# A change to a kernel

A Trainium2 kernel in raw Bass for eight cores. Each change is traced through the code before it is run; then its result is given, and at the end why.

## The inputs

The reference program's inputs, by name, type and shape, before any split over the cores:

~~~text
L0_attn_x: float32 [4, 4096, 1024]
L0_attn_qW: float32 [4, 256, 256]
L0_attn_qb: float32 [4, 256]
L0_attn_kW: float32 [4, 256, 256]
L0_attn_kb: float32 [4, 256]
L0_attn_vW: float32 [4, 256, 256]
L0_attn_vb: float32 [4, 256]
L0_attn_oW: float32 [4, 256, 256]
L0_attn_ob: float32 [4, 256]
L0_attn_J: float32 [1024]
L0_ffn_weight: float32 [1024, 1024]
L0_ffn_bias: float32 [1024]
L1_attn_Wq: float32 [1024, 1024]
L1_attn_bq: float32 [1024]
L1_attn_Wk: float32 [1024, 128]
L1_attn_bk: float32 [128]
L1_attn_Wv: float32 [1024, 128]
L1_attn_bv: float32 [128]
L1_attn_Wo: float32 [1024, 1024]
L1_attn_bo: float32 [1024]
L1_ffn_W_r: float32 [1024, 1024]
L1_ffn_W_k: float32 [1024, 1024]
L1_ffn_W_v: float32 [1024, 1024]
L1_ffn_mu_r: float32 [1024]
L1_ffn_mu_k: float32 [1024]
~~~

## The kernel

This version passes the check below. Parts that the changes do not touch are left out, as marked.

~~~python
import numpy as np
import ml_dtypes
import contextlib
import concourse.bass as bass
import concourse.mybir as mybir
from concourse.bass_utils import run_bass_kernel_spmd
F32 = mybir.dt.float32
BF16 = mybir.dt.bfloat16
F32R = mybir.dt.float32r
I32 = mybir.dt.int32
AF = mybir.ActivationFunctionType
ALU = mybir.AluOpType
AX = mybir.AxisListType
MAGIC = float(np.float32(1.5 * 2 ** 23))
D = 1024
SEQ = 4096
SPAN = 2176
NSL = SPAN // 128
QUAT_TAB = {
    (0, 0): (0, 1), (0, 1): (1, -1), (0, 2): (2, -1), (0, 3): (3, -1),
    (1, 0): (1, 1), (1, 1): (0, 1), (1, 2): (3, -1), (1, 3): (2, 1),
    (2, 0): (2, 1), (2, 1): (3, 1), (2, 2): (0, 1), (2, 3): (1, -1),
    (3, 0): (3, 1), (3, 1): (2, -1), (3, 2): (1, 1), (3, 3): (0, 1),
}
BIAS_SGN = np.array([[1, -1, -1, -1], [1, 1, 1, -1], [1, -1, 1, 1], [1, 1, -1, 1]],
                    np.float32)
TILES = [(2048, 128), (0, 512), (512, 512), (1024, 512), (1536, 512)]
NT = len(TILES)
STEPS = [(T, c, s) for T, (a, w) in enumerate(TILES) for c in range(8) for s in range(32 * w // 512)]
NST = len(STEPS)
SPP = [32 * w // 512 for a, w in TILES]
BASE = [sum(8 * SPP[t] for t in range(T)) for T in range(NT + 1)]
RING = 6
def q_tile(i):
    return (i + 1) % NT
def a_units():
    out = []
    for i in range(8):
        out += [("k", i, 0), ("k", i, 1), ("v", i, 0), ("v", i, 1)]
        if i < NT:
            out += [("q", i, 0), ("q", i, 1)]
    return out
def b_plan():
    plan = {e: {} for e in ("pe", "dve", "act", "pool", "sp")}
    def put(e, it, *what):
        plan[e].setdefault(it, []).append(what)
    def chunk(T, j, o, z, b):
        put("pool", o, "xb", T, j)
        for i in range(8):
# ... lines 50 to 69 left out
    B = BASE[1] + 134
# ... lines 71 to 78 left out
    for T in range(2, NT):
        B = BASE[T]
# ... lines 81 to 85 left out
    L = NT - 1
    B = BASE[L]
# ... lines 88 to 91 left out
    E = NST + 8
# ... lines 93 to 97 left out
    def prep(i, at):
        for n, e in enumerate(at):
            put("pe", e, "pre", *i, n)
            put("dve" if n == 1 else "act", e + 0.5, "prev", *i, n)
# ... lines 102 to 124 left out
    prep((1, -1), [E + 40 + 2.1 * n for n in range(10)])
    prep((2, -1), [E + 62.1 + 1.8 * n for n in range(10)])
    for j in range(4):
        e = E + 80 + 5 * j
        put("pe", e, "yt", L, j)
        put("act", e + 0.4, "yte", L, j)
        prep((3, j), [e + 0.5 + 0.45 * n for n in range(10)])
    for e in plan:
        plan[e] = {it: plan[e][it] for it in sorted(plan[e])}
    return plan
PAIR_AT = {"s": 0.0, "mx": 0.4, "ex": 1.38, "tp": 2.22, "pt": 2.93}
HALF_AT = {"pv": (10.29, 10.12), "na": (11.35, 10.59), "o": (13.86, 14.07), "z3": (14.17, 14.65),
           "r": (20.53, 19.33), "sga": (20.92, 21.67), "k": (22.42, 22.64), "relu": (23.77, 23.78),
           "sq": (24.72, 26.66), "v": (25.96, 24.89), "u": (25.64, 24.58)}
CHUNK_AT = {"resl": 4.9, "res": 6.08, "at": 11.44, "ate": 12.72, "st3": 14.91, "r3": 15.7, "n3": 15.16,
            "xt": 15.24, "xte": 16.27, "mix": 21.45, "sg1": 22.91, "sg2": 25.29, "z4": 29.48, "st4": 32.47,
            "r4": 34.6, "n4": 38.02, "st": 33.83}
ENGINE = {"pe": ("s", "tp", "pv", "at", "o", "xt", "r", "k", "v"),
          "dve": ("mx", "na", "z3", "st3", "n3", "u", "st4", "n4"),
          "act": ("ex", "ate", "r3", "xte", "sga", "sg1", "sg2", "relu", "r4"),
          "pool": ("resl", "res", "mix", "sq", "z4"), "sp": ("st",)}
def c_plan():
    plan = {}
    for e, names in ENGINE.items():
        seq = []
        for t in range(NSL):
            for name in names:
                if name in PAIR_AT:
                    seq += [(8 * t + p + PAIR_AT[name], name, t, p) for p in range(8)]
                elif name in HALF_AT:
                    seq += [(8 * t + HALF_AT[name][nh], name, t, nh) for nh in (0, 1)]
                else:
                    seq.append((8 * t + CHUNK_AT[name], name, t))
            seq += [(8 * t + p + PAIR_AT["pt"], "pt", t, p) for p in range(8) if e == ("act" if p % 2 else "dve")]
        plan[e] = [w[1:] for w in sorted(seq)]
    return plan
class Counts:
    def __init__(self, nc, stack, known):
        self.nc, self.stack, self.known = nc, stack, known
        self.handles, self.n, self.value = {}, {}, {}
    def handle(self, sem):
        if sem not in self.handles:
            self.handles[sem] = self.stack.enter_context(self.nc.semaphore("S_" + sem))
            self.n[sem] = 0
        return self.handles[sem]
    def up(self, sem, *key, by=1):
        h = self.handle(sem)
        self.n[sem] += by
        self.value[(sem,) + key] = self.n[sem]
        return h, by
    def at(self, sem, *key):
        if self.known and (sem,) + key not in self.known:
            raise KeyError((sem,) + key)
        return self.handle(sem), self.known.get((sem,) + key, 1)
def build_program(known):
    nc = bass.Bass("TRN2", target_bir_lowering=False)
    def din(name, shape, dt=F32):
        return nc.dram_tensor(name, shape, dt, kind="ExternalInput").ap()
    XF = din("XF", [D, SEQ])
    XST = din("XST", [SPAN, D])
    QW = din("QW", [4, 256, 256]); QB4 = din("QB4", [128, 8])
    KW = din("KW", [4, 256, 256]); KB4 = din("KB4", [128, 8])
    VW = din("VW", [4, 256, 256]); VBI = din("VBI", [1, D])
    OW = din("OW", [4, 256, 256]); OBI = din("OBI", [1, D])
    JV = din("JV", [128, 8])
    FW = din("FW", [D, D]); FB = din("FB", [1, D])
# ... lines 191 to 194 left out
    WRT = din("WRT", [D, D]); WKT = din("WKT", [D, D]); WVT = din("WVT", [D, D])
    MUR = din("MUR", [128, 8]); MUK = din("MUK", [128, 8])
    BANDM = din("BANDM", [128, 384], BF16)
    IDENT = din("IDENT", [128, 128])
    QD = nc.dram_tensor("QD", [8, 128, SPAN], BF16, kind="Internal").ap()
    WOD = nc.dram_tensor("WOD", [128, 8 * D], BF16, kind="Internal").ap()
    FWD = nc.dram_tensor("FWD", [128, 8 * D], BF16, kind="Internal").ap()
    OBD = nc.dram_tensor("OBD", [1, D], F32, kind="Internal").ap()
    Y2SP = nc.dram_tensor("Y2SP", [SPAN, D], BF16, kind="Internal").ap()
    YOUT = nc.dram_tensor("YOUT", [SPAN, D], F32, kind="ExternalOutput").ap()
    stack = contextlib.ExitStack()
    with (
        nc.sbuf_tensor("TY2", [128, 18496], F32) as TY2t,
        nc.sbuf_tensor("TY3", [128, 18944], F32) as TY3t,
        nc.sbuf_tensor("TE", [128, 20480], BF16) as TEt,
        nc.sbuf_tensor("TX", [128, 5120], F32) as TXt,
        nc.sbuf_tensor("BIASB", [128, 64], F32) as BIASB_t,
        nc.sbuf_tensor("SMALL", [128, 192], F32) as SMALL_t,
        nc.sbuf_tensor("IDB", [128, 128], BF16) as IDB_t,
        nc.psum_tensor("PALL", [128, 4096], F32) as PALL_t,
        stack,
        nc.Block() as block,
    ):
        C = Counts(nc, stack, known)
        up, at = C.up, C.at
        TY2 = TY2t.ap(); TY3 = TY3t.ap(); TE = TEt.ap(); TX = TXt.ap()
        BIASB = BIASB_t.ap(); SMALL = SMALL_t.ap(); PALL = PALL_t.ap(); IDB = IDB_t.ap()
        def bview(t, byte_off, cols):
            return t.bitcast(BF16)[:, byte_off // 2:byte_off // 2 + cols]
        def fview(t, byte_off, cols):
            return t.bitcast(F32)[:, byte_off // 4:byte_off // 4 + cols]
        def PB(b, a, n, dt=None):
            if dt is not None:
                return PALL.bitcast(dt)[:, 1024 * b + a: 1024 * b + a + n]
            return PALL[:, 512 * b + a: 512 * b + a + n]
        def KB(c, a, n, p0=0, np_=128):
            return TY3.bitcast(BF16)[p0:p0 + np_, c * SEQ + a:c * SEQ + a + n]
        def VB(sub, a, n):
            return TY2.bitcast(BF16)[:, sub * D + a:sub * D + a + n]
        ONEB = bview(TY2, 65536, 64)
        ECOL = BIASB[:, 62:63]
        def KTB(sgn, w, ih, half):
            a = (0 if sgn > 0 else 2048) + (w * 2 + ih) * 256 + half * 128
            return bview(TE, 24576, 4096)[:, a:a + 128]
        def QTB(sgn, w, ih, half):
            a = (0 if sgn > 0 else 2048) + (w * 2 + ih) * 256 + half * 128
            return bview(TE, 32768, 4096)[:, a:a + 128]
        VWB = bview(TE, 0, 8 * D)
        VPOS = bview(TY2, 61440, 2048)
        OPOS = bview(TY2, 57344, 2048)
        def OSTG(comp):
            return bview(TY2, 40960 + comp * 4096, 2048)
        VBST = fview(TY2, 36864, 1024)
        OBST = fview(TY2, 32768, 1024)
        OBROW = fview(TY2, 28672, 1024)
        def XA(p, c, a, n):
            if p == 0:
                return bview(TE, 16384, 4096)[:, c * 512 + a:c * 512 + a + n]
            return bview(TY3, 65536, 4096)[:, c * 512 + a:c * 512 + a + n]
        def SQ(h, j, n):
            return TX[:, h * 2048 + j * 512:h * 2048 + j * 512 + n]
        VBB = TX[:, 4096:5120]
        ONEF = TX[:, 0:128]
        def QS(h, j, n):
            return bview(TY2, 65792 + h * 4096, 2048)[:, j * 512:j * 512 + n]
        WB = bview(TE, 0, 8 * D)
        def EXPS(m):
            return bview(TE, 16384, RING * 1024)[:, (m % RING) * 1024:(m % RING + 1) * 1024]
        OBB = fview(TE, 28672, 1024)
        def QB(c, a, n, p0=0, np_=128):
            return TE[p0:p0 + np_, 16384 + c * 512 + a:16384 + c * 512 + a + n]
        def Z(j):
            return TX[:, (j % 4) * 1024:(j % 4 + 1) * 1024]
        FBB = TX[:, 4096:5120]
        def ATT(T, c):
            k = (8 * T + c - 8) % 10 * 512 if T else 4096 + 128 * c
            return bview(TY3, 65536, 5120)[:, k:k + TILES[T][1]]
        TQ = fview(TY2, 65792, 512)
        MQ = fview(TY2, 67840, 512)
        XD = bview(TY2, 69888, 1024)
        XDT = bview(TY2, 71936, 1024)
        def Y2O(T, j):
            return XD if T < NT - 1 else bview(TY2, 51200 + 2048 * j, 1024)
        def TEV(T):
            return "teva" if T == NT - 1 else "tev"
        FWB = bview(TY2, 34816, 8 * D)
        def WFF(T):
            return WB if T < NT - 1 else FWB
        W1QB = bview(TY3, 0, 8 * D)
        W1KB = bview(TY3, 16384, D)
        W1VB = bview(TY3, 18432, D)
        XLAST = bview(TY3, 20480, D)
        B1VB = fview(TY3, 22528, 128)
        def X2(i, ic, a, n):
            t = bview(TY3, 24576 + 8192 * i, 4096) if i < 4 else XLAST
            w = 512 if i < 4 else 128
            return t[:, ic * w + a:ic * w + a + n]
        def K1(a, n, p0=0, np_=128):
            return TY3.bitcast(BF16)[p0:p0 + np_, 28672 + a:28672 + a + n]
        def V1(kc, n=1):
            return bview(TE, 32768 + kc * 256, n * 128)
        def Q1(c, a, n, p0=0, np_=128):
            return TY2.bitcast(BF16)[p0:p0 + np_, c * SPAN + a:c * SPAN + a + n]
        W1OB = bview(TE, 0, 8 * D)
        WRB = bview(TY2, 34816, 8 * D)
        WKB = bview(TE, 16384, 8 * D)
        WVB = bview(TY3, 0, 8 * D)
        def PT(t, p):
            return bview(TY2, 51200 + ((8 * t + p) % 9) * 1536, 768)
        def PX(t, p):
            return bview(TY3, 24576 + (p % 4) * 1536, 768)
        def Z3(t):
            return fview(TY3, 30720 + (t % 2) * 4096, D)
        def X3(t):
            return bview(TY3, 38912 + (t % 4) * 2048, D)
        def Z4(t):
            return fview(TY3, 47104 + (t % 2) * 4096, D)
        ATM1 = bview(TY3, 55296, D)
        B1BB, EX, RL, DF, MF = (fview(TX, 4096 * k, D) for k in range(5))
        XK, SG, KA, AT1 = (bview(TY2, 65792 + 2048 * k, D) for k in range(4))
        def X3T(t):
            return bview(TY3, 65536 + (t % 2) * 2064, 1032).rearrange("p (c x) -> p c x", x=129)
        XR = bview(TY3, 69664, D)
        BAND = bview(TY3, 71712, 384)
        def EDGES(hh):
            return bview(TY3, 71712 + 128 * hh, 512).rearrange("p (x c) -> p x c", c=256)[64 * hh:64 * hh + 64, :, 0:64]
        MU = fview(TY3, 72480, 16)
        def DEN(t, a, n):
            return SMALL[:, (t % 2) * 16 + a:(t % 2) * 16 + a + n]
        def NEGM(t, a, n):
            return SMALL[:, 32 + (t % 2) * 16 + a:32 + (t % 2) * 16 + a + n]
        UNITS = a_units()
        NU = len(UNITS)
        UIDX = {u: i for i, u in enumerate(UNITS)}
        BP = b_plan()
        PREP = [(i, -1, oc) for i in (4, 0, 1, 2) for oc in range(10)]
        for j in range(4):
            PREP += [(NT - 1, j, "yt")] + [(3, j, oc) for oc in range(10)]
        pbank = {w: n % 4 for n, w in enumerate(PREP)}
        def part_of(i, j):
            return (0, TILES[q_tile(i)][1]) if j < 0 else (128 * j, 128)
        def readout(w):
            return ("yte",) + w[:2] if w[2] == "yt" else ("prevv" if w[2] == 1 else "prev",) + w
        CP = c_plan()
        tbank = {w: n % 2 for n, w in enumerate(w for w in CP["pe"] if w[0] in ("tp", "at", "xt"))}
        LASTB = (NT - 1, TILES[-1][1] // 128 - 1)
        def prev_chunk(T, j):
            if T == "w":
                return ("w", j - 1) if j else None
            if j:
                return (T, j - 1)
            return (T - 1, TILES[T - 1][1] // 128 - 1) if T else ("w", 7)
        @block.sync
        def _(y):
            y.dma_start(out=SMALL[:, 0:8], in_=JV).then_inc(*up("jload", by=16))
            y.dma_start(out=SMALL[:, 8:16], in_=KB4).then_inc(*up("kb4", by=16))
            y.dma_start(out=VBST, in_=VBI.broadcast_to([128, D])).then_inc(*up("vbst", by=16))
            y.dma_start(out=SMALL[:, 16:24], in_=QB4).then_inc(*up("qb4", by=16))
            y.dma_start(out=OBST, in_=OBI.broadcast_to([128, D])).then_inc(*up("obst", by=16))
            for comp in range(4):
                y.wait_ge(*at("ostg", comp))
# ... lines 356 to 365 left out
            def q_load(T, c):
                a, w = TILES[T]
                y.dma_start(out=QB(c, 0, w), in_=QD[c, :, a:a + w]).then_inc(*up("ql%d" % c, T, by=16))
# ... lines 369 to 379 left out
            def beside(it):
                for name, *k in BP["sp"].get(it, ()):
                    if name == "fw":
                        if k[0] >= 4:
                            y.wait_ge(*at("quant", "w", k[0] - 4))
                        y.dma_start(out=Z(k[0]), in_=FW[128 * k[0]:128 * k[0] + 128, :]
                                    ).then_inc(*up("zl%d" % (k[0] % 4), "w", k[0], by=16))
                    elif name == "fwst":
                        y.wait_ge(*at("tev", "w", 7))
                        y.dma_start(out=FWD, in_=WB).then_inc(*up("fwst", by=16))
                    elif name == "wld":
                        T, which = k
                        y.wait_ge(*at("fwst"))
                        if which == "o":
                            y.wait_ge(*at("wost"))
                            if T:
                                y.wait_ge(*at("fmm", T - 1, TILES[T - 1][1] // 128 - 1, 1))
                            y.dma_start(out=WB, in_=WOD).then_inc(*up("wld", T, which, by=16))
                        else:
                            y.wait_ge(*(at("omm", T, TILES[T][1] // 128 - 1, 1) if T < NT - 1 else at("pv", NST - 1)))
                            y.dma_start(out=WFF(T), in_=FWD).then_inc(*up("wld", T, which, by=16))
                    elif name == "xld":
                        T, j = k
                        if T > 1 or T == 1 and j == 0:
                            y.wait_ge(*at("y2sp", T - 1, j))
                        else:
                            y.wait_ge(*at("quant", "w", 4 + j))
                        r0 = TILES[T][0] + 128 * j
                        y.dma_start(out=Z(j), in_=XST[r0:r0 + 128, :]).then_inc(*up("zl%d" % j, T, j, by=16))
                    elif name == "y2":
                        T, j = k
                        r0 = TILES[T][0] + 128 * j
                        y.wait_ge(*at("n2", T, j))
                        y.dma_start(out=Y2SP[r0:r0 + 128, :], in_=Y2O(T, j)).then_inc(*up("y2sp", T, j, by=16))
                    elif name == "x2":
                        i, = k
                        a, w = TILES[q_tile(i)]
                        y.wait_ge(*at("y2sp", q_tile(i), w // 128 - 1))
                        y.wait_ge(*at("sc", BASE[4] + (4 + i if i < 4 else 3) * SPP[4] - 1))
                        y.dma_start_transpose((bview(TY3, 24576 + 8192 * i, 4096) if i < 4 else XLAST
                                               ).rearrange("p (c n) -> p c n", n=w), Y2SP[a:a + w, :]
                                              ).then_inc(*up("x2_%d" % i, by=16))
# ... lines 422 to 441 left out
        def _(g):
            def table(dst, W_ap, sem):
                g.dma_start(out=dst.rearrange("p (w h c) -> p w h c", h=2, c=256),
                            in_=W_ap.rearrange("w (h p) c -> p w h c", p=128)).then_inc(*up(sem, by=16))
            def x_load(i):
                src = XF[:, 512 * i:512 * i + 512].rearrange("(c p) n -> p c n", p=128)
                dst = (bview(TE, 16384, 4096) if i % 2 == 0 else bview(TY3, 65536, 4096)
                       ).rearrange("p (c n) -> p c n", n=512)
                if i >= 2:
                    kind = ("q" if i - 2 < NT else "v", i - 2, 1)
                    g.wait_ge(*at("amm", UIDX[kind], 3))
                for c in range(0, 8, 4):
                    g.dma_start(out=dst[:, c:c + 4, :], in_=src[:, c:c + 4, :]).then_inc(*up("x%d" % (i % 2), i, by=16))
# ... lines 455 to 475 left out
            def weight(dst, W_ap, sem):
                g.dma_start(out=dst.rearrange("p (c n) -> p c n", c=8), in_=W_ap.rearrange("(c p) n -> p c n", p=128)
                            ).then_inc(*up(sem, by=16))
            def beside(it):
                for name, *k in BP["pool"].get(it, ()):
                    if name == "xb":
                        T, j = k
                        g.wait_ge(*at("obb"))
                        g.wait_ge(*at("zl%d" % j, T, j))
                        g.tensor_tensor(Z(j), Z(j), OBB, ALU.add).then_inc(*up("xb", T, j))
                    elif name == "xf":
                        T, j = k
                        g.wait_ge(*at("fbb"))
                        g.wait_ge(*at("quant", T, j))
                        g.tensor_tensor(Z(j), Z(j), FBB, ALU.add).then_inc(*up("xf", T, j))
                    elif name == "w1qkv":
                        g.wait_ge(*at("sc", BASE[4] + 2 * SPP[4] - 1))
                        weight(W1QB, W1Q, "w1q")
                        g.wait_ge(*at("sc", BASE[4] + 3 * SPP[4] - 1))
                        weight(W1KB, W1K, "w1k")
                        weight(W1VB, W1V, "w1v")
                        g.dma_start(out=B1VB, in_=B1V.broadcast_to([128, 128])).then_inc(*up("b1v", by=16))
                    elif name == "w1o":
                        g.wait_ge(*at("omm", NT - 1, 3, 1))
                        weight(W1OB, W1O, "w1o")
                    elif name == "wk":
                        g.wait_ge(*at("pv", NST - 1))
                        g.wait_ge(*at("xb", NT - 1, 3))
                        weight(WKB, WKT, "wk")
                    else:
                        g.wait_ge(*at("fmm", NT - 1, 3, 1))
                        weight(WRB, WRT, "wr")
            for it in BP["pool"]:
                beside(it)
            g.wait_ge(*at("y2sp", *LASTB))
            g.wait_ge(*at("pre", *PREP[-1]))
            weight(WVB, WVT, "wv")
            g.memset(X3T(1)[:, :, 128:129], 0.0).then_inc(*up("x3zero"))
            for name, t, *k in CP["pool"]:
                if name == "resl":
                    if t >= 2:
                        g.wait_ge(*at("n3", t - 2))
                    else:
                        g.wait_ge(*at("pre", *PREP[-1]))
                    g.dma_start(out=Z3(t), in_=Y2SP[128 * t:128 * t + 128, :]).then_inc(*up("resl%d" % (t % 2), t, by=16))
                elif name == "res":
                    g.wait_ge(*at("b1o"))
                    g.wait_ge(*at("resl%d" % (t % 2), t))
                    g.tensor_tensor(Z3(t), Z3(t), B1BB, ALU.add).then_inc(*up("res", t))
                elif name == "mix":
                    new, old = X3T(t)[:, :, 1:129], X3T(t)[:, :, 0:128]
                    d3, m3 = (f.rearrange("p (c x) -> p c x", x=128) for f in (DF, MF))
                    g.wait_ge(*at("xte", t))
                    g.wait_ge(*at("xte", t - 1) if t else at("x3zero"))
                    g.tensor_copy(X3T(t)[:, :, 0:1], X3T(t - 1)[:, :, 128:129]).then_inc(*up("edge", t))
                    g.wait_ge(*at("edge", t))
                    if t:
                        g.wait_ge(*at("mix", t - 1, 1))
                    g.tensor_tensor(d3, new, old, ALU.subtract).then_inc(*up("dif", t))
                    g.wait_ge(*at("dif", t))
                    g.wait_ge(*at("mu"))
                    for i, (dst, name_) in enumerate(((XR, "rmm"), (XK, "kmm"))):
                        if i:
                            g.wait_ge(*at("mix", t, 0))
                        if t:
                            g.wait_ge(*at(name_, t - 1, 0))
                            g.wait_ge(*at(name_, t - 1, 1))
                        g.tensor_tensor(m3, d3, MU[:, 8 * i:8 * i + 8].unsqueeze(2).broadcast_to([128, 8, 128]), ALU.mult
                                        ).then_inc(*up("mixm", t, i))
                        g.wait_ge(*at("mixm", t, i))
                        g.tensor_tensor(dst.rearrange("p (c x) -> p c x", x=128), m3, old, ALU.add
                                        ).then_inc(*up("mix", t, i))
                elif name == "sq":
                    nh, = k
                    g.wait_ge(*at("relu", t, nh))
                    if t:
                        g.wait_ge(*at("vmm", t - 1, 0))
                        g.wait_ge(*at("vmm", t - 1, 1))
                    rl = RL[:, 512 * nh:512 * nh + 512]
                    g.tensor_tensor(KA[:, 512 * nh:512 * nh + 512], rl, rl, ALU.mult).then_inc(*up("sq2", t, nh))
                else:
                    g.wait_ge(*at("u", t, 0))
                    g.wait_ge(*at("u", t, 1))
                    g.tensor_tensor(Z4(t), Z4(t), X3(t), ALU.add).then_inc(*up("z4", t))
        @block.scalar
        def _(s):
# ... lines 562 to 582 left out
            def rstd_b(name, T, j):
                base = 96 + 16 * j if name == "r1" else 160
                var = SMALL[:, base + 13:base + 14]
                s.wait_ge(*at(name + "v", T, j))
                s.activation(var, var, AF.Ln, bias=1e-5).then_inc(*up(name + "ln", T, j))
                s.wait_ge(*at(name + "ln", T, j))
                s.activation(var, var, AF.Exp, scale=-0.5).then_inc(*up(name, T, j))
            def beside(it):
                for name, T, j, *k in BP["act"].get(it, ()):
                    if name in ("r1", "r2"):
                        rstd_b(name, T, j)
                        continue
                    if name == "tev":
                        s.wait_ge(*at("tmm", T, j))
                        s.wait_ge(*at("fmm", *prev_chunk(T, j), 1))
                        s.activation(XDT, PB(4, 0, 1024, BF16), AF.Copy).then_inc(*up("teva", T, j))
                        continue
                    if name == "yte":
                        s.wait_ge(*at("yt", T, j))
                        s.activation(bview(TY3, 24576 + 8192 * 3, 4096).rearrange("p (c n) -> p c n", n=512)
                                     [:, :, 128 * j:128 * j + 128],
                                     PB(pbank[(T, j, "yt")], 0, 1024, BF16).rearrange("p (c n) -> p c n", n=128),
                                     AF.Copy).then_inc(*up("yte", T, j))
                        continue
                    oc, = k
                    x, w = part_of(T, j)
                    a = TILES[q_tile(T)][0] + x
                    s.wait_ge(*at("pre", T, j, oc))
                    s.wait_ge(*at("b1"))
                    if oc == 0:
                        dst, col = K1(128 + a, w), 40
                    else:
                        dst, col = Q1(oc - 2, a, w), 30 + oc
                        if (T, j, oc) == PREP[2]:
                            s.wait_ge(*at("pvf", NT - 1, 7))
                    s.activation(dst, PB(pbank[(T, j, oc)], 0, w), AF.Identity, bias=BIASB[:, col:col + 1]
                                 ).then_inc(*up("prev", T, j, oc))
            s.wait_ge(*at("cv"))
            s.activation(ECOL, BIASB[:, 63:64], AF.Exp).then_inc(*up("ec"))
            for m in range(NST):
                beside(m)
# ... lines 624 to 627 left out
                             ).then_inc(*up("exp", m))
            for it in BP["act"]:
                if it >= NST:
                    beside(it)
            s.wait_ge(*at("y2sp", *LASTB))
            for name, t, *k in CP["act"]:
                if name == "ex":
                    p, = k
                    s.wait_ge(*at("mx", t, p))
                    for hh in (0, 1):
                        c = 2 * p + hh
                        if hh == 0 and 8 * t + p >= 4:
                            s.wait_ge(*at("tp", t if p > 3 else t - 1, (p - 4) % 8))
                        op = s.activation(PX(t, p)[:, hh * 384:hh * 384 + 384], PB(2 * (p % 2) + hh, 0, 384), AF.Exp,
                                          bias=NEGM(t, c, 1), scale=1.0, accum_out=DEN(t, 8 * hh + p, 1))
                    op.then_inc(*up("ex", t, p))
                elif name == "pt":
                    p, = k
# ... lines 646 to 656 left out
                elif name == "xte":
                    s.wait_ge(*at("xtm", t))
                    if t >= 2:
                        s.wait_ge(*at("mix", t - 2, 1))
                        s.wait_ge(*at("edge", t - 1))
                    s.activation(X3T(t)[:, :, 1:129], PB(4 + tbank[("xt", t)], 0, D, BF16).rearrange(
                        "p (c x) -> p c x", x=128), AF.Copy).then_inc(*up("xte", t))
                elif name == "sga":
                    nh, = k
# ... lines 666 to 694 left out
        def _(v):
            def chain(op):
                op.then_inc(*up("dv", C.n.get("dv", 0)))
                v.wait_ge(C.handle("dv"), C.n["dv"])
# ... lines 699 to 736 left out
            def big_weight(dst, pos, comp):
                for ob in range(4):
                    w_idx, sgn = QUAT_TAB[(ob, comp)]
                    op = v.tensor_scalar(dst.rearrange("p (h c) -> p h c", c=D)[:, :, ob * 256:(ob + 1) * 256],
                                         pos[:, w_idx * 512:(w_idx + 1) * 512].rearrange("p (h c) -> p h c", c=256),
                                         float(sgn), None, ALU.mult)
                return op
# ... lines 744 to 827 left out
            def beside(it):
                for name, T, j, *k in BP["dve"].get(it, ()):
                    if name == "quant":
                        quant(T, j)
                    elif name == "tev":
                        v.wait_ge(*at("tmm", T, j))
                        src = PB(4, 0, 1024, BF16)
                        if T == "w":
                            v.tensor_copy(WB.rearrange("p (c o) -> p c o", o=D)[:, :, j * 128:j * 128 + 128],
                                          src.rearrange("p (c o) -> p c o", o=128)).then_inc(*up("tev", T, j))
                        else:
                            p = prev_chunk(T, j)
                            if p[0] != "w":
                                v.wait_ge(*at("fmm", *p, 1))
                            v.tensor_copy(XDT, src).then_inc(*up("tev", T, j))
                    elif name == "z1":
                        add_stats("z1", j, T, "omm", 96 + 16 * j, ("xb", T, j))
                    elif name == "n1":
                        v.wait_ge(*at("r1", T, j))
                        v.tensor_scalar(Z(j), Z(j), SMALL[:, 108 + 16 * j:109 + 16 * j],
                                        SMALL[:, 109 + 16 * j:110 + 16 * j], ALU.subtract, ALU.mult
                                        ).then_inc(*up("n1", T, j))
                    elif name == "z2":
                        add_stats("z2", j, T, "fmm", 160, ("xf", T, j))
                    elif name == "prev":
                        x, w = part_of(T, j)
                        if (T, j, 1) == PREP[1]:
                            v.wait_ge(*at("sc", NST - 1))
                            v.memset(K1(0, 128), 0.0)
                            v.memset(K1(128 + SPAN, 128), 0.0)
                            v.memset(V1(0), 0.0)
                            v.memset(V1(1 + NSL), 0.0).then_inc(*up("pads"))
                            v.wait_ge(*at("b1v"))
                        v.wait_ge(*at("pre", T, j, 1))
                        v.tensor_tensor(V1(1 + 4 * T + x // 128, w // 128).rearrange("p (c d) -> p c d", d=128),
                                        PB(pbank[(T, j, 1)], 0, w).rearrange("p (c d) -> p c d", d=128),
                                        B1VB.unsqueeze(1).broadcast_to([128, w // 128, 128]), ALU.add
                                        ).then_inc(*up("prevv", T, j, 1))
                    elif name == "n2":
                        v.wait_ge(*at("r2", T, j))
                        if T < NT - 1 and j + 1 < TILES[T][1] // 128:
                            v.wait_ge(*at("tmm", T, j + 1))
                        elif T < NT - 1 and j:
                            v.wait_ge(*at("y2sp", T, j - 1))
                        v.tensor_scalar(Y2O(T, j), Z(j), SMALL[:, 172:173], SMALL[:, 173:174], ALU.subtract, ALU.mult
                                        ).then_inc(*up("n2", T, j))
            def att_out(T, c):
                w = TILES[T][1]
                NM, DN = MQ[:, 0:w], TQ[:, 0:w]
# ... lines 877 to 901 left out
                elif old >= 8:
                    v.wait_ge(*at("omm", old // 8, TILES[old // 8][1] // 128 - 1, 1))
                v.tensor_tensor(ATT(T, c)[:, 0:w], NM, DN, ALU.mult).then_inc(*up("att", T, c))
                v.wait_ge(*at("att", T, c))
            for n in range(NST + 8):
# ... lines 907 to 911 left out
            for it in BP["dve"]:
                if it >= NST + 8:
                    beside(it)
            v.wait_ge(*at("y2sp", *LASTB))
            NA_FIRST = 0 if HALF_AT["na"][0] < HALF_AT["na"][1] else 1
            for name, t, *k in CP["dve"]:
                if name == "mx":
                    p, = k
                    s_ = PALL[:, 1024 * (p % 2):1024 * (p % 2) + 1024].rearrange("p (b x) -> p b x", x=512)[:, :, 0:384]
                    v.wait_ge(*at("s1", t, p))
                    if t >= 2 and p == 0:
                        v.wait_ge(*at("ex", t - 2, 7))
                    v.tensor_reduce(NEGM(t, 2 * p, 2), s_, AX.X, ALU.max, negate=True).then_inc(*up("mx", t, p))
                elif name == "pt":
                    p, = k
# ... lines 927 to 931 left out
                elif name == "na":
                    nh, = k
                    if nh == NA_FIRST:
                        v.wait_ge(*at("ex", t, 7))
                        chain(v.reciprocal(SMALL[:, 176:192], DEN(t, 0, 16)))
                        if t:
# ... lines 938 to 944 left out
                elif name == "z3":
                    nh, = k
                    zh = Z3(t)[:, nh * 512:nh * 512 + 512]
                    v.wait_ge(*at("res", t))
                    v.wait_ge(*at("omm1", t, nh))
                    v.tensor_tensor(zh, PB(6 + nh, 0, 512), zh, ALU.add).then_inc(*up("z3", t, nh))
                elif name in ("st3", "st4"):
                    z, base = (Z3(t), 128) if name == "st3" else (Z4(t), 144)
                    if name == "st3":
                        v.wait_ge(*at("z3", t, 0))
                        v.wait_ge(*at("z3", t, 1))
                        if t:
                            v.wait_ge(*at("n3", t - 1))
                    else:
                        v.wait_ge(*at("z4", t))
                        if t:
                            v.wait_ge(*at("n4", t - 1))
                    for nh in range(2):
                        op = v.bn_stats(SMALL[:, base + 6 * nh:base + 6 * nh + 6], z[:, nh * 512:nh * 512 + 512])
                    chain(op)
                    v.bn_aggr(SMALL[:, base + 12:base + 14], SMALL[:, base:base + 12]
                              ).then_inc(*up("r3v" if name == "st3" else "r4v", t))
                elif name == "n3":
                    v.wait_ge(*at("r3", t))
                    if t >= 4:
                        v.wait_ge(*at("z4", t - 4))
                    v.tensor_scalar(X3(t), Z3(t), SMALL[:, 140:141], SMALL[:, 141:142], ALU.subtract, ALU.mult
                                    ).then_inc(*up("n3", t))
                elif name == "u":
                    nh, = k
                    v.wait_ge(*at("vmm", t, nh))
                    v.wait_ge(*at("sg2", t))
                    if t >= 2:
                        v.wait_ge(*at("yout%d" % (t % 2), t - 2))
                    v.tensor_tensor(Z4(t)[:, nh * 512:nh * 512 + 512], PB(6 + nh, 0, 512), SG[:, nh * 512:nh * 512 + 512],
                                    ALU.mult).then_inc(*up("u", t, nh))
                else:
                    v.wait_ge(*at("r4", t))
# ... lines 983 to 985 left out
        def _(t):
# ... lines 987 to 1028 left out
            def sums_by_head(m, first, last):
                for d in (0, 1):
                    for hh in (0, 1):
                        op = t.matmul(PB(7, 0, 512)[64 * hh:64 * hh + 64, :], ONEB,
                                      EXPS(m + d)[:, hh * 512:hh * 512 + 512], start=(first and d == 0),
                                      stop=(last and d == 1), tile_position=(0, 64 * hh))
                return op
# ... lines 1036 to 1066 left out
            def free(b):
                if bank[b]:
                    t.wait_ge(*at(*bank[b]))
# ... lines 1070 to 1079 left out
            def beside(it):
                for name, T, j, *part in BP["pe"].get(it, ()):
                    if name == "o":
                        if part[0] == 0:
                            t.wait_ge(*at("wld", T, "o"))
                            t.wait_ge(*at("att", T, 7))
                        product("omm", T, j, part[0], lambda ic: ATT(T, ic)[:, 128 * j:128 * j + 128],
                                WB, "z1")
                    elif name == "t":
                        t.wait_ge(*at("quant", T, j))
                        t.wait_ge(*at("idb"))
                        free(4)
                        for c in range(8):
                            op = t.transpose(PB(4, c * 128, 128, BF16), XD[:, c * 128:c * 128 + 128], IDB)
                        op.then_inc(*up("tmm", T, j))
                        bank[4] = (TEV(T), T, j)
                    elif name == "yt":
                        n = PREP.index((T, j, "yt"))
                        t.wait_ge(*at("n2", T, j))
                        t.wait_ge(*at(*readout(PREP[n - 4])))
                        for c in range(8):
                            op = t.transpose(PB(pbank[PREP[n]], c * 128, 128, BF16), Y2O(T, j)[:, c * 128:c * 128 + 128],
                                             IDB)
                        op.then_inc(*up("yt", T, j))
                    elif name == "pre":
                        oc, = part
                        n = PREP.index((T, j, oc))
                        if oc == 0:
                            t.wait_ge(*(at("x2_%d" % T) if j < 0 else at("yte", NT - 1, j)))
                        if n < 3:
                            t.wait_ge(*at(("w1k", "w1v", "w1q")[oc]))
                        if n >= 4:
                            t.wait_ge(*at(*readout(PREP[n - 4])))
                        elif n == 0:
                            t.wait_ge(*at("exp", NST - 1))
                        a, w = part_of(T, j)
                        dst = PB(pbank[PREP[n]], 0, w)
                        for x in range(0, w, 128 if oc == 1 else w):
                            for ic in range(8):
                                if oc == 1:
                                    op = t.matmul(dst[:, x:x + 128], X2(T, ic, a + x, 128),
                                                  W1VB[:, 128 * ic:128 * ic + 128], start=(ic == 0), stop=(ic == 7))
                                else:
                                    lhsT = (W1KB[:, 128 * ic:128 * ic + 128] if oc == 0 else
                                            W1QB[:, D * ic + 128 * (oc - 2):D * ic + 128 * (oc - 1)])
                                    op = t.matmul(dst, lhsT, X2(T, ic, a, w), start=(ic == 0), stop=(ic == 7))
                        op.then_inc(*up("pre", T, j, oc))
                    else:
                        if part[0] == 0:
                            t.wait_ge(*at("wld", T, "f"))
                            t.wait_ge(*at(TEV(T), T, j))
                        product("fmm", T, j, part[0], lambda ic: XDT[:, 128 * ic:128 * ic + 128], WFF(T), "z2")
# ... lines 1132 to 1140 left out
            for it in BP["pe"]:
                if it >= NST + 8:
                    beside(it)
            t.wait_ge(*at("y2sp", *LASTB))
            t.wait_ge(*at("band"))
            t.wait_ge(*at("pads"))
            t.wait_ge(*at("prev", 3, 3, 9))
            t.wait_ge(*at("prevv", 3, 3, 1))
            bank[6] = ("pvf", NT - 1, 7)
            bank[7] = ("pvf", NT - 1, 7)
            def square(name, t_, nh, lhs, weight, done):
                free(6 + nh)
                for ic in range(8):
                    op = t.matmul(PB(6 + nh, 0, 512), lhs[:, 128 * ic:128 * ic + 128],
                                  weight[:, ic * D + nh * 512:ic * D + nh * 512 + 512], start=(ic == 0), stop=(ic == 7))
                op.then_inc(*up(name, t_, nh))
                bank[6 + nh] = done
            for name, t_, *k in CP["pe"]:
                if name == "s":
                    p, = k
                    if 8 * t_ + p >= 2:
                        t.wait_ge(*at("ex", t_ if p > 1 else t_ - 1, (p - 2) % 8))
                    whole = t_ == 0 and p < 2
                    if whole:
                        for hh in (0, 1):
                            t.matmul(PB(2 * p + hh, 0, 384), IDB, BAND, start=True, stop=False, skip_group_check=True)
                    for hf in (0, 1):
# ... lines 1168 to 1181 left out
                elif name == "tp":
                    p, = k
                    b_ = 4 + tbank[("tp", t_, p)]
                    t.wait_ge(*at("ex", t_, p))
                    free(b_)
                    for x in range(6):
# ... lines 1188 to 1220 left out
                elif name == "r":
                    nh, = k
                    t.wait_ge(*at("mix", t_, 0))
                    t.wait_ge(*at("wr"))
                    square("rmm", t_, nh, XR, WRB, ("sga", t_, nh))
                elif name == "k":
                    nh, = k
                    t.wait_ge(*at("mix", t_, 1))
                    t.wait_ge(*at("wk"))
                    free(6 + nh)
                    for oc in range(4 * nh, 4 * nh + 4):
                        for ic in range(8):
                            op = t.matmul(PB(6 + nh, (oc % 4) * 128, 128), WKB[:, ic * D + oc * 128:ic * D + oc * 128 + 128],
                                          XK[:, 128 * ic:128 * ic + 128], start=(ic == 0), stop=(ic == 7))
                    op.then_inc(*up("kmm", t_, nh))
                    bank[6 + nh] = ("relu", t_, nh)
                else:
                    nh, = k
                    t.wait_ge(*at("sq2", t_, 0))
                    t.wait_ge(*at("sq2", t_, 1))
                    t.wait_ge(*at("wv"))
                    square("vmm", t_, nh, KA, WVB, ("u", t_, nh))
        values = C.value
    return nc, values
def build():
    return build_program(build_program({})[1])[0]
# ... lines 1247 to 1290 left out
def out_slice(core):
    return (0, 0, SEQ - SPAN + 129) if core % 2 == 0 else (129, SEQ - SPAN + 129, SPAN - 129)
def kernel(**inputs):
    nc = build()
    in_maps = [make_inputs(c, inputs) for c in range(8)]
    res = run_bass_kernel_spmd(nc, in_maps, core_ids=list(range(8)))
    out = np.empty((4, SEQ, D), np.float32)
    for c in range(8):
        l0, g0, n = out_slice(c)
        out[c // 2, g0:g0 + n] = res.results[c]["YOUT"][l0:l0 + n]
    return out
~~~

## The check

Each version is built for the chip and then run in the instruction-level simulator with its race detector on. The run must end, and the outputs must be finite and agree with the reference within bounds. A version can fail by a data race, a semaphore race, a deadlock, NaN or inf, wrong values, a read of memory that it has not written, or a refusal by the build. The simulator fills memory that was never written with NaN and refuses most reads of bytes that still belong to an earlier tile.

## Change 1, to the kernel above

~~~diff
--- before.py
+++ after.py
@@ -40,6 +40,9 @@
         if i < NT:
             out += [("q", i, 0), ("q", i, 1)]
     return out
+KEPT = 0
+LATE = [(j, part) for j in range(KEPT, 4) for part in range(3)]
+LATE_OC = ((0, 2, 3, 4), (5, 6, 7, 8), (9, 1))
 def b_plan():
     plan = {e: {} for e in ("pe", "dve", "act", "pool", "sp")}
     def put(e, it, *what):
@@ -128,7 +131,8 @@
         e = E + 80 + 5 * j
         put("pe", e, "yt", L, j)
         put("act", e + 0.4, "yte", L, j)
-        prep((3, j), [e + 0.5 + 0.45 * n for n in range(10)])
+        if j < KEPT:
+            prep((3, j), [e + 0.5 + 0.45 * n for n in range(10)])
     for e in plan:
         plan[e] = {it: plan[e][it] for it in sorted(plan[e])}
     return plan
@@ -137,8 +141,9 @@
            "r": (20.53, 19.33), "sga": (20.92, 21.67), "k": (22.42, 22.64), "relu": (23.77, 23.78),
            "sq": (24.72, 26.66), "v": (25.96, 24.89), "u": (25.64, 24.58)}
 CHUNK_AT = {"resl": 4.9, "res": 6.08, "at": 11.44, "ate": 12.72, "st3": 14.91, "r3": 15.7, "n3": 15.16,
-            "xt": 15.24, "xte": 16.27, "mix": 21.45, "sg1": 22.91, "sg2": 25.29, "z4": 29.48, "st4": 32.47,
+            "xt": 15.24, "xte": 16.27, "mix": 21.45, "mixk": 20.6, "sg1": 22.91, "sg2": 25.29, "z4": 29.48, "st4": 32.47,
             "r4": 34.6, "n4": 38.02, "st": 33.83}
+LATE_AT = (1.5, 0.8)
 ENGINE = {"pe": ("s", "tp", "pv", "at", "o", "xt", "r", "k", "v"),
           "dve": ("mx", "na", "z3", "st3", "n3", "u", "st4", "n4"),
           "act": ("ex", "ate", "r3", "xte", "sga", "sg1", "sg2", "relu", "r4"),
@@ -148,6 +153,10 @@
     for e, names in ENGINE.items():
         seq = []
         for t in range(NSL):
+            if t == NSL - 1 and e == "dve":
+                names += ("mixk", "sq", "z4")
+            elif t == NSL - 1 and e == "pool":
+                names = ("resl", "res", "mix")
             for name in names:
                 if name in PAIR_AT:
                     seq += [(8 * t + p + PAIR_AT[name], name, t, p) for p in range(8)]
@@ -156,6 +165,14 @@
                 else:
                     seq.append((8 * t + CHUNK_AT[name], name, t))
             seq += [(8 * t + p + PAIR_AT["pt"], "pt", t, p) for p in range(8) if e == ("act" if p % 2 else "dve")]
+        for n, (j, part) in enumerate(LATE):
+            at_ = LATE_AT[0] + LATE_AT[1] * n
+            if e == "pe":
+                seq.append((at_, "p3", j, part))
+            elif e == "act":
+                seq.append((at_ + 0.7, "p3e", j, part))
+            elif e == "dve" and part == 2:
+                seq.append((at_ + 1, "p3v", j))
         plan[e] = [w[1:] for w in sorted(seq)]
     return plan
 class Counts:
@@ -309,7 +326,8 @@
             return bview(TY3, 38912 + (t % 4) * 2048, D)
         def Z4(t):
             return fview(TY3, 47104 + (t % 2) * 4096, D)
-        ATM1 = bview(TY3, 55296, D)
+        ATM1 = bview(TY3, 20480, D)
+        MFK = fview(TY3, 16384, D)
         B1BB, EX, RL, DF, MF = (fview(TX, 4096 * k, D) for k in range(5))
         XK, SG, KA, AT1 = (bview(TY2, 65792 + 2048 * k, D) for k in range(4))
         def X3T(t):
@@ -329,7 +347,8 @@
         BP = b_plan()
         PREP = [(i, -1, oc) for i in (4, 0, 1, 2) for oc in range(10)]
         for j in range(4):
-            PREP += [(NT - 1, j, "yt")] + [(3, j, oc) for oc in range(10)]
+            PREP += [(NT - 1, j, "yt")] + [(3, j, oc) for oc in range(10) if j < KEPT]
+        FIRST = (3, KEPT - 1) if KEPT else (2, -1)
         pbank = {w: n % 4 for n, w in enumerate(PREP)}
         def part_of(i, j):
             return (0, TILES[q_tile(i)][1]) if j < 0 else (128 * j, 128)
@@ -508,15 +527,16 @@
             for it in BP["pool"]:
                 beside(it)
             g.wait_ge(*at("y2sp", *LASTB))
-            g.wait_ge(*at("pre", *PREP[-1]))
-            weight(WVB, WVT, "wv")
             g.memset(X3T(1)[:, :, 128:129], 0.0).then_inc(*up("x3zero"))
             for name, t, *k in CP["pool"]:
                 if name == "resl":
                     if t >= 2:
                         g.wait_ge(*at("n3", t - 2))
                     else:
-                        g.wait_ge(*at("pre", *PREP[-1]))
+                        g.wait_ge(*at("pre", 2, -1, 9))
+                        if t == 1:
+                            g.wait_ge(*at("p3", *LATE[-1]))
+                            weight(WVB, WVT, "wv")
                     g.dma_start(out=Z3(t), in_=Y2SP[128 * t:128 * t + 128, :]).then_inc(*up("resl%d" % (t % 2), t, by=16))
                 elif name == "res":
                     g.wait_ge(*at("b1o"))
@@ -534,7 +554,7 @@
                     g.tensor_tensor(d3, new, old, ALU.subtract).then_inc(*up("dif", t))
                     g.wait_ge(*at("dif", t))
                     g.wait_ge(*at("mu"))
-                    for i, (dst, name_) in enumerate(((XR, "rmm"), (XK, "kmm"))):
+                    for i, (dst, name_) in enumerate(((XR, "rmm"), (XK, "kmm"))[:1 if t == NSL - 1 else 2]):
                         if i:
                             g.wait_ge(*at("mix", t, 0))
                         if t:
@@ -631,7 +651,17 @@
                     beside(it)
             s.wait_ge(*at("y2sp", *LASTB))
             for name, t, *k in CP["act"]:
-                if name == "ex":
+                if name == "p3e":
+                    part, = k
+                    s.wait_ge(*at("p3", t, part))
+                    b_, a = 6 + LATE.index((t, part)) % 2, 1536 + 128 * t
+                    for n, oc in enumerate(LATE_OC[part]):
+                        if oc != 1:
+                            op = s.activation(K1(128 + a, 128) if oc == 0 else Q1(oc - 2, a, 128), PB(b_, 128 * n, 128),
+                                              AF.Identity, bias=BIASB[:, 40:41] if oc == 0 else
+                                              BIASB[:, 30 + oc:31 + oc])
+                    op.then_inc(*up("p3e", t, part))
+                elif name == "ex":
                     p, = k
                     s.wait_ge(*at("mx", t, p))
                     for hh in (0, 1):
@@ -915,7 +945,11 @@
             v.wait_ge(*at("y2sp", *LASTB))
             NA_FIRST = 0 if HALF_AT["na"][0] < HALF_AT["na"][1] else 1
             for name, t, *k in CP["dve"]:
-                if name == "mx":
+                if name == "p3v":
+                    v.wait_ge(*at("p3e", t, 2))
+                    v.tensor_tensor(V1(13 + t), PB(6 + LATE.index((t, 2)) % 2, 128, 128), B1VB, ALU.add
+                                    ).then_inc(*up("p3v", t))
+                elif name == "mx":
                     p, = k
                     s_ = PALL[:, 1024 * (p % 2):1024 * (p % 2) + 1024].rearrange("p (b x) -> p b x", x=512)[:, :, 0:384]
                     v.wait_ge(*at("s1", t, p))
@@ -956,7 +990,7 @@
                         if t:
                             v.wait_ge(*at("n3", t - 1))
                     else:
-                        v.wait_ge(*at("z4", t))
+                        v.wait_ge(*(at("z4", t) if t < NSL - 1 else at("z4v")))
                         if t:
                             v.wait_ge(*at("n4", t - 1))
                     for nh in range(2):
@@ -970,6 +1004,26 @@
                         v.wait_ge(*at("z4", t - 4))
                     v.tensor_scalar(X3(t), Z3(t), SMALL[:, 140:141], SMALL[:, 141:142], ALU.subtract, ALU.mult
                                     ).then_inc(*up("n3", t))
+                elif name == "mixk":
+                    old = X3T(t)[:, :, 0:128]
+                    d3, m3 = (f.rearrange("p (c x) -> p c x", x=128) for f in (DF, MFK))
+                    v.wait_ge(*at("dif", t))
+                    v.wait_ge(*at("mu"))
+                    v.wait_ge(*at("kmm", t - 1, 0))
+                    v.wait_ge(*at("kmm", t - 1, 1))
+                    chain(v.tensor_tensor(m3, d3, MU[:, 8:16].unsqueeze(2).broadcast_to([128, 8, 128]), ALU.mult))
+                    v.tensor_tensor(XK.rearrange("p (c x) -> p c x", x=128), m3, old, ALU.add).then_inc(*up("mixk"))
+                elif name == "sq":
+                    nh, = k
+                    v.wait_ge(*at("relu", t, nh))
+                    v.wait_ge(*at("vmm", t - 1, 0))
+                    v.wait_ge(*at("vmm", t - 1, 1))
+                    rl = RL[:, 512 * nh:512 * nh + 512]
+                    v.tensor_tensor(KA[:, 512 * nh:512 * nh + 512], rl, rl, ALU.mult).then_inc(*up("sqv", nh))
+                elif name == "z4":
+                    v.wait_ge(*at("u", t, 0))
+                    v.wait_ge(*at("u", t, 1))
+                    v.tensor_tensor(Z4(t), Z4(t), X3(t), ALU.add).then_inc(*up("z4v"))
                 elif name == "u":
                     nh, = k
                     v.wait_ge(*at("vmm", t, nh))
@@ -1144,8 +1198,9 @@
             t.wait_ge(*at("y2sp", *LASTB))
             t.wait_ge(*at("band"))
             t.wait_ge(*at("pads"))
-            t.wait_ge(*at("prev", 3, 3, 9))
-            t.wait_ge(*at("prevv", 3, 3, 1))
+            t.wait_ge(*at("prev", *FIRST, 9))
+            t.wait_ge(*at("prevv", *FIRST, 1))
+            t.wait_ge(*at("yte", NT - 1, 3))
             bank[6] = ("pvf", NT - 1, 7)
             bank[7] = ("pvf", NT - 1, 7)
             def square(name, t_, nh, lhs, weight, done):
@@ -1156,8 +1211,27 @@
                 op.then_inc(*up(name, t_, nh))
                 bank[6 + nh] = done
             for name, t_, *k in CP["pe"]:
-                if name == "s":
+                if name == "p3":
+                    part, = k
+                    b_ = 6 + LATE.index((t_, part)) % 2
+                    free(b_)
+                    for n, oc in enumerate(LATE_OC[part]):
+                        for ic in range(8):
+                            x = X2(3, ic, 128 * t_, 128)
+                            if oc == 1:
+                                op = t.matmul(PB(b_, 128 * n, 128), x, W1VB[:, 128 * ic:128 * ic + 128],
+                                              start=(ic == 0), stop=(ic == 7))
+                            else:
+                                lhsT = (W1KB[:, 128 * ic:128 * ic + 128] if oc == 0 else
+                                        W1QB[:, D * ic + 128 * (oc - 2):D * ic + 128 * (oc - 1)])
+                                op = t.matmul(PB(b_, 128 * n, 128), lhsT, x, start=(ic == 0), stop=(ic == 7))
+                    op.then_inc(*up("p3", t_, part))
+                    bank[b_] = ("p3v", t_) if part == 2 else ("p3e", t_, part)
+                elif name == "s":
                     p, = k
+                    if p == 0 and t_ - 11 in range(KEPT, 4):
+                        t.wait_ge(*at("p3e", t_ - 11, 2))
+                        t.wait_ge(*at("p3v", t_ - 11))
                     if 8 * t_ + p >= 2:
                         t.wait_ge(*at("ex", t_ if p > 1 else t_ - 1, (p - 2) % 8))
                     whole = t_ == 0 and p < 2
@@ -1225,7 +1299,7 @@
                     square("rmm", t_, nh, XR, WRB, ("sga", t_, nh))
                 elif name == "k":
                     nh, = k
-                    t.wait_ge(*at("mix", t_, 1))
+                    t.wait_ge(*(at("mix", t_, 1) if t_ < NSL - 1 else at("mixk")))
                     t.wait_ge(*at("wk"))
                     free(6 + nh)
                     for oc in range(4 * nh, 4 * nh + 4):
@@ -1236,8 +1310,8 @@
                     bank[6 + nh] = ("relu", t_, nh)
                 else:
                     nh, = k
-                    t.wait_ge(*at("sq2", t_, 0))
-                    t.wait_ge(*at("sq2", t_, 1))
+                    for hf in (0, 1):
+                        t.wait_ge(*(at("sq2", t_, hf) if t_ < NSL - 1 else at("sqv", hf)))
                     t.wait_ge(*at("wv"))
                     square("vmm", t_, nh, KA, WVB, ("u", t_, nh))
         values = C.value
~~~

### Trace

1. The diff, hunk by hunk.
- `KEPT = 0`, `LATE` (12 pairs), `LATE_OC`: new constants.
- `b_plan`: `prep((3, j), ...)` no longer planned in phase B.
- `CHUNK_AT` gains `mixk` 20.6; `LATE_AT` is new.
- `c_plan`: at t = 16 DVE gains `mixk`, `sq`, `z4`, and Pool keeps `resl`, `res`, `mix`; `p3`, `p3e`, `p3v` are added.
- `ATM1` moves to TY3 byte 20480; `MFK` is new at 16384.
- `PREP` shrinks to 44 entries; `FIRST` = (2, -1).
- Pool: the `wv` load and the `resl` waits change; `mix` makes one product at t = 16.
- ACT: `p3e`. DVE: `p3v`, `mixk`, `sq` (`sqv`), `z4` (`z4v`), and the `st4` wait.
- PE: prologue waits, `p3` on banks 6 and 7, waits in `s`, `k`, `v`.

2. `PREP` and banks 0 to 3. The list holds 40 tile products and then four `yt`, n = 40..43 on banks 0..3, each waiting for `readout(PREP[n-4])`, n = 36..39. The old prologue waits named `prev 3,3,9`, which no longer exists; they now name `prev (2,-1,9)` and `prevv (2,-1,1)`, both still incremented. The `yt` outputs in banks 0..3 are drained by `yte`, and `t.wait_ge(*at("yte", NT - 1, 3))` stands before the first `s`. Banks 0..3 are covered.

3. `X2(3)` bytes: 49152..57344 in TY3. Does a phase C buffer overwrite it before `p3` has read it? `Z4(0)` is 47104..51200 and `Z4(1)` 51200..55296, so both overlap. `Z4` is first written by `u(0)`, after `vmm(0)`, which PE issues near 24.89; the last `p3` is at 1.5 + 0.8·11 = 10.3, and matmuls complete in program order by the Trainium skill's page on TensorE. Old `ATM1` at 55296 overlapped too, and it moved to 20480..22528, the old `XLAST`, whose reader was tile 4's preparation, finished before phase C. `B1VB` begins at 22528, untouched. `X3` ends at 47104, `Z3` at 38912, `PX` at 30720: all below 49152.

4. `WVB` covers `W1QB` (0..16384), which `p3` reads. The load now follows `g.wait_ge(*at("p3", *LATE[-1]))` at `resl` t = 1, so it is ordered. `MFK` at 16384..20480 covers `W1KB` and `W1VB`; its first write is at t = 16, after `kmm(15)`, hence after every `p3`. Closed.

5. The `p3` trips. n = 0 uses bank 6 and n = 1 bank 7, with `free` on `pvf`. n = 2 (j 0, part 2) uses bank 6 after `p3e(0,0)` and leaves `("p3v", 0)`. n = 4 at 4.7 waits for `p3v(0)`, placed on DVE at 1.5 + 1.6 + 1 = 4.1, behind `mx(3)` at 3.4 and `pt(0)` at 2.93, neither of which needs n = 4. n = 11 at 10.3 uses bank 7, after `pv(0, 1)` at 10.12; whichever bank entry `pv` leaves is in left-out lines. Each 128-column group ends before the next `start` in the bank, and by the PSUM page `first_mm` clears bits and not data, so finished columns survive.

6. Readers of the late columns. `p3e(j)` writes K1 and Q1 block 12 + j, and `p3v` writes `V1(13 + j)`. K1 has 128 padding columns before it, so a 384-column window at chunk t reaches block t + 1; chunk 11 first reaches block 12. The waits at t_ = 11..14, p = 0, for `p3e(t_-11, 2)` and `p3v(t_-11)` match. `p3v` waits for `p3e` of part 2, so ACT and DVE do not read that bank together.

7. Pool's earlier start. `x3zero` writes inside 67600..69664 of TY3, where `ATT` lived. `y2sp LASTB` follows the last `fmm`, which follows the last `omm` on PE, so the `ATT` readers are done. `resl` for t 0 and 1 overwrites 30720..38912, covering X2(0) and X2(1), and waits for `pre (2,-1,9)`. Closed.

8. `mixk` at t = 16. It waits for `dif(16)`, `mu` and `kmm(15)` twice, then writes `MFK` through `chain` and writes `XK`. Pool's `mix(16)` reads the same DF and old columns, read against read. `kmm(16)` waits for `mixk`. Its DVE key is 128 + 20.6 = 148.6, and `kmm(15)` sits on PE at 120 + 22.64. No circle here. All operands are SBUF fp32 or bf16 views that DVE may use.

9. `sq` at t = 16 on DVE. Previously `sq` ran on Pool and `u` on DVE, so the numbers in `HALF_AT` compared two queues. Now both enter one `seq`, sorted by key. `"sq": (24.72, 26.66)` and `"u": (25.64, 24.58)` with 8·16 = 128 give, on DVE: `u(16,1)` 152.58, `sq(16,0)` 152.72, `u(16,0)` 153.64, `sq(16,1)` 154.66. Thus `u(16,1)` is issued before either `sq`.

10. Does `u(16,1)` need the squares? It begins `v.wait_ge(*at("vmm", t, nh))`, that is `vmm(16,1)`. PE issues `v(16,1)` at 152.89, first of the two `v` halves (the other is 153.96), and that branch runs `for hf in (0, 1): t.wait_ge(... at("sqv", hf))`, needing both `sqv 0` and `sqv 1`. These increments come only from DVE's two `sq`, behind `u(16,1)` on the same queue.

11. Could an earlier increment release it? `vmm` gains two counts per chunk, in PE order nh 1 then nh 0, so `vmm(16,1)` is count 33 of 34, and chunks 0..15 supply only 32. `sqv` has its only two increments in this chunk. DVE executes its queue in order (the Trainium skill calls VectorE strict FIFO), and a wait blocks all after it. The circle is DVE `u(16,1)` → PE `vmm(16,1)` → DVE `sq(16,0)`, `sq(16,1)`, on every schedule. `c_plan` and `HALF_AT` are printed in full and nothing re-sorts them.

12. `z4` at 128 + 29.48 and `st4` at 160.47 follow the `u` items on DVE and would be ordered properly by themselves; they are never reached.

13. Weighing. The moved buffers and late products look ordered, with only `pv`'s bank entry unseen. The cycle in the last chunk is certain. The forecast is that the run proceeds through chunk 15, then stops with DVE and PE waiting on each other, a deadlock.

Verdict before the run: it deadlocks (chance of passing: 2 in 100).

### Result

The version deadlocked.

~~~text
DeadlockException: Deadlock detected!
simulate(): machine quiescent with 5 timeline(s) still parked — deadlock:
  Core 0: PE waits for DVE, DVE waits for PE.
  Core 0: PE is stuck at I-32497 (EventSemaphore, just after kernel.py:1307): S_sqv (Sem250) is 0 and must be >= 1. DVE I-10131 (TensorTensor, kernel.py:1022) would add 1, but comes 7 instructions after I-10124, where DVE is stuck; 1 more instruction would add to it.
  Core 0: DVE is stuck at I-10124 (EventSemaphore, just before kernel.py:1033): S_vmm (Sem184) is 32 and must be >= 33. PE I-32508 (Matmult, kernel.py:1209) would add 1, but comes 11 instructions after I-32497, where PE is stuck; 1 more instruction would add to it.
  Core 0: SP is stuck at I-325 (EventSemaphore, just before kernel.py:457): S_n4 (Sem144) is 15 and must be >= 16. DVE I-10144 (TensorScalarPtr, kernel.py:1037) would add 1, but comes 20 instructions after I-10124, where DVE is stuck; 1 more instruction would add to it.
  Core 0: PL is stuck at I-32535 (EventSemaphore, just after kernel.py:579): barrier_Pool_Activation_PE_DVE_SP_gather (Sem96) is 0 and must be >= 4. ACT I-32526 (Drain, just after kernel.py:723) would add 1, but comes 5 instructions after I-6391, where ACT is stuck; 3 more instructions would add to it.
  Core 0: ACT is stuck at I-6391 (EventSemaphore, just before kernel.py:721): S_r4v (Sem223) is 16 and must be >= 17. DVE I-10150 (BNStatsAggregate, kernel.py:999) would add 1, but comes 26 instructions after I-10124, where DVE is stuck.
~~~

## Trying a fix

Steps 9 to 11 found this circle: DVE at I-10124, `u(16,1)`, needs `S_vmm` 33 and has 32; PE at I-32497 needs `S_sqv` 1, due from I-10131, 7 instructions later on DVE. Both `sq` keys have to precede 24.58, the earlier `u` key; `HALF_AT` holds the fault, and Pool's order can stay.

~~~diff
--- before.py
+++ after.py
@@ -140,5 +140,5 @@
 HALF_AT = {"pv": (10.29, 10.12), "na": (11.35, 10.59), "o": (13.86, 14.07), "z3": (14.17, 14.65),
            "r": (20.53, 19.33), "sga": (20.92, 21.67), "k": (22.42, 22.64), "relu": (23.77, 23.78),
-           "sq": (24.72, 26.66), "v": (25.96, 24.89), "u": (25.64, 24.58)}
+           "sq": (24.3, 24.4), "v": (25.96, 24.89), "u": (25.64, 24.58)}
 CHUNK_AT = {"resl": 4.9, "res": 6.08, "at": 11.44, "ate": 12.72, "st3": 14.91, "r3": 15.7, "n3": 15.16,
             "xt": 15.24, "xte": 16.27, "mix": 21.45, "mixk": 20.6, "sg1": 22.91, "sg2": 25.29, "z4": 29.48, "st4": 32.47,
~~~

On DVE the keys become 152.3 and 152.4 for `sq`, before `st4(15)` at 152.47 and `u(16,1)` at 152.58. The squares need `relu(16)` and `vmm(15)`, neither behind them. Pool's list keeps its order, since no Pool key modulo 8 lies between 0.3 and 2.66 except `sq` itself. The risk is a race that the deadlock hid, in the moved buffers or in left-out lines; the circle itself is surely gone. Chance of passing: 88 in 100.

The patched version passed the check.

The run confirms that the circle is gone and that no race showed behind it; the patched version was not run on a chip. The patch cures the fault. "Both `sq` keys have to precede 24.58" holds while the `u` keys stay where they are; what chunk 16 needs is both `sq` ahead of the first `u` on DVE. Raising only the `u` keys, past 26.66, would also put `u(t,1)` behind `na(t+2,1)`, at 26.59 on the same scale, and whether that is safe rests on the left-out lines of `pv` and `na`. That `relu(16)` needs nothing sorted later on DVE rests on left-out lines of the ACT block and on the passing run. The patch adds an order: DVE now waits for `relu(16)` before `st4(15)`. Separate keys for chunk 16 in `c_plan` would be another place.

## Why change 1 failed

The deciding rule comes from the code, with the Trainium skill's strict FIFO for VectorE: a blocked wait holds everything behind it on its queue. In the passing kernel "sq" ran on Pool, so `u` could wait ahead of it on DVE. A chip would hang too, since both waits are in the program (not run).

The trace in hindsight. Steps 9 to 11 decided it, and they hold. Step 13 is slightly off: the run did not finish chunk 15, for `S_n4` stood at 15, so `n4(15)`, at DVE key 120 + 38.02 = 158.02, was still behind the stuck wait and SP was parked on it. Step 7's range 30720..38912 overlaps X2(0) and X2(1) and does not cover them whole, which changes nothing in its conclusion. Step 5 left `pv`'s bank entry to left-out lines, and step 6 took the 384-column window's reach from left-out `s` lines; the failing run reached chunk 16, so neither blocked it, and the patched version passed with both unchanged.

To carry over. When work moves from one engine's queue to another's under a schedule sorted by time keys, compare its keys with those of the work already on that queue, and follow each blocking wait to see whether its increment depends on something sorted later there.
